# A change to a kernel

A Trainium2 kernel in raw Bass. Each change is traced through the code before it is run; then its result is given, and at the end why.

## The kernel

This version passes the check below. Parts that the changes do not touch are left out, as marked.

~~~python
from contextlib import ExitStack
import numpy as np
import concourse.bass as bass
from concourse import mybir
F32 = mybir.dt.float32
F32R = mybir.dt.float32r
I32 = mybir.dt.int32
ALU = mybir.AluOpType
ACT = mybir.ActivationFunctionType
AX = mybir.AxisListType
P = 128
D = 256
DC = D // P
T = 512
# ... lines 15 to 21 left out
IM = DI // P
# ... lines 23 to 25 left out
LN_EXP = "natural_log_exp_and_others"
# ... lines 27 to 35 left out
SA, CA, GA, SB, CB, GB = (DC * i for i in range(6))
def build(nc, a, y_fm, x2_store=None):
    B = a["x_fm"].shape[0] - 1
    ctx = ExitStack()
    with ctx:
        def sb(name, shape, dt=F32):
            return ctx.enter_context(nc.sbuf_tensor(name, shape, dt))
        def sem(name):
            s = ctx.enter_context(nc.semaphore(name))
            sems.append(s)
            return s
# ... lines 47 to 62 left out
        s1 = sb("s1", [P, HM])
        s2 = sb("s2", [P, HM])
        sh1 = sb("sh1", [P, HM])
# ... lines 66 to 72 stand in the diff
        eps = sb("eps", [P, 1])
        mod = [sb(f"mod{i}", [P, 6 * DC, B]) for i in range(2)]
        m0 = sb("m0", [P, 6 * DC])
# ... lines 76 to 84 left out
        with nc.sbuf_tensor("xp", [P, IM, T], F32) as xp:
# ... lines 86 to 97 left out
        with nc.sbuf_tensor("room", [P, 19968], F32) as room:
# ... lines 99 to 101 left out
        hb = sb("hb", [P, 8, T])
# ... lines 103 to 110 left out
        REST = 7168
# ... lines 112 to 114 left out
        acc = part(5120, IM, T)
        k_ver = part(REST, 2, DC, T)
        q_ver = part(REST + 2048, 2, DC, T)
# ... lines 118 to 122 left out
        qk_rs = part(REST + 15360, 2, T)
# ... lines 124 to 127 left out
        z_s = part(REST + 16384, IM, T)
# ... lines 129 to 138 left out
        def bank(i):
            return ps[:, i, :]
        loaded = sem("loaded")
        set_pe, set_act, set_dve, set_pool = (sem(f"set_{e}") for e in ("pe", "act", "dve", "pool"))
        x_loaded = sem("x_loaded")
        stored = sem("stored")
        mod_ready = sem("mod_ready")
        ln_mean, ln_cent, ln_sq, ln_var, ln_log, ln_rstd, ln_norm, ln_out = (
# ... lines 147 to 153 stand in the diff
            sem(n) for n in ("o_copied", "o_summed", "o_inverted", "o_spread", "o_turned", "o_normed", "att_out", "att_added"))
        w_loaded = [sem(f"w_loaded{i}") for i in range(3)]
        rest_loaded = [sem(f"rest_loaded{i}") for i in range(2)]
        hi_stored = [sem(f"hi_stored{i}") for i in range(3)]
        lo_stored = [sem(f"lo_stored{i}") for i in range(2)]
        stage_loaded = [sem(f"stage_loaded{i}") for i in range(3)]
        w_rounded, w_split, w_measured, flag_turned = (sem(n) for n in ("w_rounded", "w_split", "w_measured", "flag_turned"))
        up_done, gate_ready, gated_up, up_rounded, mid_done, gelu_done, hid_split, ffn_added = (
            sem(n) for n in ("up_done", "gate_ready", "gated_up", "up_rounded", "mid_done", "gelu_done", "hid_split", "ffn_added"))
        h_rounded, h_split, att_in = (sem(n) for n in ("h_rounded", "h_split", "att_in"))
        xp_done, xp_copied, xd_done, xd_copied, xd_split, dt_done, dt_min, dt_exp, dt_log, dt_ready, u_ready, acc_init = (
            sem(n) for n in ("xp_done", "xp_copied", "xd_done", "xd_copied", "xd_split", "dt_done", "dt_min", "dt_exp", "dt_log",
                             "dt_ready", "u_ready", "acc_init"))
        b_spread, c_spread, a_ready, b_ready, scanned, y_ready, acc_done = (
            sem(n) for n in ("b_spread", "c_spread", "a_ready", "b_ready", "scanned", "y_ready", "acc_done"))
        tail_cols, tail_b, tail_c, tail_a, tail_u, tail_scanned, tail_y, tail_acc = (
            sem(n) for n in ("tail_cols", "tail_b", "tail_c", "tail_a", "tail_u", "tail_scanned", "tail_y", "tail_acc"))
        z_done, z_ready, gated, out_done, out_added = (sem(n) for n in ("z_done", "z_ready", "gated", "out_done", "out_added"))
        tok_done, tok_copied, quantised, back_done, back_copied, ff_done, ff_added, out_ready, rotated = (
            sem(n) for n in ("tok_done", "tok_copied", "quantised", "back_done", "back_copied", "ff_done", "ff_added", "out_ready", "rotated"))
# ... lines 174 to 189 left out
        def dve_scale(dve, k):
            dve.wait_ge(ln_rstd, k)
            dve.tensor_tensor(ln_x[:, :, :], ln_x[:, :, :], bcast_c(ln_s[:, 1, :]), ALU.mult).then_inc(ln_norm, 1)
# ... lines 193 to 197 left out
        def act_rstd(act, k, bk):
            act.wait_ge(ln_var, k)
            act.activation(ln_s[:, 0, :], bank(bk), ACT.Ln, bias=eps[:, 0:1]).then_inc(ln_log, 1)
            act.wait_ge(ln_log, k)
            act.activation(ln_s[:, 1, :], ln_s[:, 0, :], ACT.Exp, scale=-0.5).then_inc(ln_rstd, 1)
        def act_affine(act, dst, k, m, scale, shift):
            act.wait_ge(ln_norm, k)
            for c in range(DC):
                act.activation(dst[:, c, :], ln_x[:, c, :], ACT.Identity, bias=m[:, shift + c:shift + c + 1],
                               scale=m[:, scale + c:scale + c + 1]).then_inc(ln_out, 1)
        QN = 13
        Q_POOL = (3, 12)
        def quant(eng, rows, G, own, n, i):
# ... lines 211 to 231 left out
            elif i == 9:
                ins = eng.scalar_tensor_tensor(t2, t2, 16.0, p2, ALU.mult, ALU.is_ge)
            elif i == 10:
                ins = eng.scalar_tensor_tensor(t2, t2, 0.125, p2, ALU.mult, ALU.mult)
            elif i == 11:
                ins = eng.tensor_tensor(t1, t1, t2, ALU.subtract)
            else:
                ins = eng.tensor_tensor(rows, t1, q_sc[:, 0:G, None].to_broadcast([P, G, QB]), ALU.mult)
# ... lines 240 to 248 left out
        grp = part(REST + 400, DC * 2 * D // HS)
        ffw = part(REST + 1024, DC * D // QB, QB)
        tmp_g = part(REST + 1536, 2 * 2 * DC * B)
# ... lines 252 to 258 stand in the diff
            n_set = len(SETUP_LOADS) + 10
            @block.sync
            def _(sp):
# ... lines 262 to 276 left out
            def _(act):
                act.wait_ge(loaded, 16 * n_set)
                act.activation(c_s, c_in, ACT.Silu).then_inc(set_act, 1)
                act.activation(a_neg[:, :, :].rearrange("p a b -> p (a b)"), a_log, ACT.Exp).then_inc(set_act, 1)
# ... lines 281 to 289 left out
            def _(pe):
# ... lines 291 to 298 left out
                pe.wait_ge(set_dve, QN)
# ... lines 300 to 308 left out
            def _(dve):
                dve.wait_ge(loaded, 16 * n_set)
                for i in range(QN):
                    quant(dve, ffw, DC * D // QB, set_dve, 0, i)
                w_h = wqk[:, :, :].rearrange("p c (h s) -> p (c h) s", s=HS)
                G = DC * 2 * D // HS
                dve.tensor_reduce(grp, w_h, AX.X, ALU.add).then_inc(set_dve, 1)
                dve.wait_ge(set_dve, QN + 1)
                dve.tensor_scalar(grp, grp, 1.0 / HS, None, ALU.mult).then_inc(set_dve, 1)
                dve.wait_ge(set_dve, QN + 2)
                dve.tensor_tensor(w_h, w_h, grp[:, :, None].to_broadcast([P, G, HS]), ALU.subtract).then_inc(set_dve, 1)
                for p in range(2):
                    dve.tensor_scalar(qkw[:, 4 * p:4 * p + 2], qk_in[:, 0:2], pair_cols[:, p:p + 1], 1.0 / float(np.sqrt(HS)),
                                      ALU.mult, ALU.mult).then_inc(set_dve, 1)
                    dve.tensor_scalar(qkw[:, 4 * p + 2:4 * p + 4], qk_in[:, 2:4], pair_cols[:, p:p + 1], None, ALU.mult).then_inc(set_dve, 1)
                dve.wait_ge(set_dve, QN + 7)
                for p in range(2):
# ... lines 326 to 332 stand in the diff
                        v = mod[i][:, at:at + DC, :]
                        dve.tensor_scalar(v, v, 1.0, None, ALU.add).then_inc(set_dve, 1)
                        n += 1
                    for j, at in enumerate((GA, GB)):
                        v = mod[i][:, at:at + DC, :].rearrange("p a b -> p (a b)")
                        t = tmp_g[:, j * DC * B:(j + 1) * DC * B]
                        dve.tensor_scalar(t, v, 0.0, 2.0, ALU.is_ge, ALU.mult).then_inc(set_dve, 1)
                        dve.scalar_tensor_tensor(v, v, -1.0, v, ALU.mult, ALU.max).then_inc(set_dve, 1)
                        n += 2
                        dve.wait_ge(set_dve, n)
                        dve.tensor_scalar(v, v, 0.25, None, ALU.max).then_inc(set_dve, 1)
                        n += 1
                        dve.wait_ge(set_dve, n)
# ... lines 346 to 352 stand in the diff
        stage = part(0, 3, HM * P)
        def split_sync(sp):
            for t in range(FT + 2):
# ... lines 356 to 405 left out
        def part_a(b, att, fin, pre, ks, first=False):
# ... lines 407 to 409 left out
            def pair_of(v, h):
                return v[:, 2 * h:2 * h + 2, :]
            with nc.Block() as block:
# ... lines 413 to 423 left out
                def _(pool):
                    def clear():
                        if fin:
                            pool.memset(hb[:, 4:8, :].rearrange("p (a b) t -> p a b t", b=2)[:, :, 1, 0:1], 0.0).then_inc(tail_cols, 1)
                        if att:
                            pool.memset(v_pad.rearrange("p a b c -> p (a b c)"), 0.0).then_inc(pads_clear, 1)
                            pool.memset(row_max.rearrange("p a b c -> p (a b c)"), 0.0).then_inc(pads_clear, 1)
                            pool.wait_ge(pads_clear, 1)
                            pool.memset(v_pad[:, :, :, HS:HS + 1], 1.0).then_inc(ones_set, 1)
                    def causal_probs(quad, u):
                        if att:
# ... lines 435 to 438 left out
                    def spread_sums(quad):
                        if att:
                            pool.wait_ge(o_inverted, quad + 1)
                            if quad >= 1:
                                pool.wait_ge(o_turned, quad)
                            pool.tensor_copy(o_rep.rearrange("p t (g r) -> p (t g) r", r=32),
                                             o_rec[:, :, None].to_broadcast([P, TT * 4, 32])).then_inc(o_spread, 1)
                    def tail_add(j):
                        if fin:
                            for h in range(2):
                                pool.wait_ge(tail_y, IM * j + 2 * h + 2)
# ... lines 450 to 462 stand in the diff
                    clear()
                    tail_add(0)
                    tail_add(1)
                    causal_probs(0, 0)
                    tail_add(2)
# ... lines 468 to 481 stand in the diff
                    quant_at(0, 12)
                    spread_sums(2)
# ... lines 484 to 490 left out
                def _(pe):
                    def pre_mean():
                        if pre:
                            pe_mean(pe, xb, k_pre, FB)
                    def pre_var():
                        if pre:
                            pe_var(pe, k_pre, FA)
                    def tail_spread(which, j):
                        if fin:
                            if which == 1:
                                pe.wait_ge(tail_u, IM * (j + 1))
                            elif j >= 1:
                                pe.wait_ge(tail_y, IM * j)
                            row = which * NS + NS - TAIL + j
                            pe.matmul(bank(SPREAD), bc_sel[:, row:row + 1].to_broadcast([P, P]), bc_parts[:, :], start=True,
                                      stop=True).then_inc((tail_b, tail_c)[which], 1)
# ... lines 507 to 515 left out
                    def head_var(i):
                        if att:
                            pe.wait_ge(qk_squared, i + 1)
                            if i >= 2:
                                pe.wait_ge(qk_normed, i - 1)
# ... lines 521 to 531 left out
                    def gate_in(m):
                        if fin:
                            if m >= 2:
                                pe.wait_ge(z_ready, m - 1)
# ... lines 536 to 541 left out
                    def in_proj(m):
                        if pre:
# ... lines 544 to 546 left out
                            elif fin:
                                pe.wait_ge(z_ready, 3 + m)
# ... lines 549 to 551 left out
                    def x_proj():
                        if pre:
                            pe.wait_ge(xp_copied, IM)
                            for m in range(IM):
                                mm = pe.matmul(bank(FB), wxp[:, m, :], xp[:, m, :], start=(m == 0), stop=(m == IM - 1))
                            mm.then_inc(xd_done, 1)
                    def dt_proj(m):
                        if pre:
# ... lines 560 to 562 left out
                            if m >= 2:
                                pe.wait_ge(dt_min, m - 1)
                            pe.matmul(bank((FA, FB)[m % 2]), wdt[:, m * P:(m + 1) * P], x_dbl, start=True, stop=True).then_inc(dt_done, 1)
                    def out_proj(m):
                        if fin:
                            pe.wait_ge(gated, IM)
                            if pre:
                                pe.wait_ge(dt_min, 3 + m)
                            for k in range(IM):
                                mm = pe.matmul(bank((FA, FB)[m]), wout[:, k, m * P:(m + 1) * P], acc[:, k, :], start=(k == 0), stop=(k == IM - 1))
                            mm.then_inc(out_done, 1)
# ... lines 574 to 588 left out
                    def fin_back(pair):
                        if fin:
                            pe.wait_ge(quantised, QN * (pair + 1))
                            rows = xd_rows[:, pair, :, :].rearrange("p a b -> p (a b)")
                            for c in range(DC):
                                for t in range(2):
                                    mm = pe.transpose(bank((FA, FB)[pair])[:, c * BACK_N + t * P:c * BACK_N + (t + 1) * P],
                                                      rows[:, t * D + c * P:t * D + (c + 1) * P], ident[:, :])
                            mm.then_inc(back_done, 1)
                    def fin_ff(m):
                        if fin:
                            pe.wait_ge(back_copied, 2)
                            for c in range(DC):
                                mm = pe.matmul(bank((FA, FB)[m]), wdq[:, c, m * P:(m + 1) * P], xd_t[:, c, :], start=(c == 0), stop=(c == DC - 1))
                            mm.then_inc(ff_done, 1)
                    def scores(quad, u):
                        if not att:
                            return
# ... lines 607 to 613 stand in the diff
                            pe.wait_ge(q_shifted, quad)
                        else:
                            pe.wait_ge(exp_done, 3 * (quad - 1) + u)
                        for i, at in S_GROUPS[u]:
                            w = (i + 1) * P
                            for g in range(4):
                                r = slice(32 * g, 32 * g + 32)
                                pe.matmul(bank(g)[:, at:at + w], q_ver[r, p, c, i * P:(i + 1) * P], k_ver[r, p, c, 0:w], start=True, stop=False)
# ... lines 622 to 624 left out
                    def turn_max(quad):
                        if att:
# ... lines 627 to 648 left out
                    def values(quad, u):
# ... lines 650 to 652 left out
                        if u == 0:
                            if quad >= 1:
                                pe.wait_ge(o_normed, quad)
                            else:
                                pe.wait_ge(v_copied, 2)
                                pe.wait_ge(ones_set, 1)
# ... lines 659 to 706 left out
                    tail_spread(1, 1)
                    scores(0, 2)
                    turn_max(0)
                    tail_spread(0, 2)
# ... lines 711 to 714 left out
                    tail_spread(1, 2)
# ... lines 716 to 718 left out
                    tail_spread(0, 3)
                    values(0, 0)
                    scores_turned(0, 1)
# ... lines 722 to 727 stand in the diff
                    turn_max(1)
                    values(0, 2)
                    scores(2, 0)
# ... lines 731 to 781 left out
                def _(act):
# ... lines 783 to 786 left out
                    def att_norm():
                        if att:
                            act.wait_ge(mod_ready, 1)
                            for c in range(DC):
                                act.activation(h_ln[:, c, :], ln_x[:, c, :], ACT.Identity, bias=m0[:, SA + c:SA + c + 1],
                                               scale=m0[:, CA + c:CA + c + 1]).then_inc(att_in, 1)
                    def tail_decay(j, *ms):
                        if fin:
                            for m in ms:
                                if j >= 1:
                                    act.wait_ge(tail_scanned, IM * (j - 1) + 2 * (m // 2) + 2)
                                n = NS - TAIL + j
                                act.activation(hb[:, 4 + m, m % 2:T], dt[:, m, m % 2:T], ACT.Identity, bias=1.0,
                                               scale=a_neg[:, m, n:n + 1]).then_inc(tail_a, 1)
                    def pre_square():
                        if pre:
                            act_square(act, k_pre)
                    def pre_rstd():
                        if pre:
                            act_rstd(act, k_pre, FA)
                    def pre_affine():
                        if pre:
                            if fin:
                                act.wait_ge(z_done, IM)
                            act_affine(act, h3, k_pre, m1, CA, SA)
                    def square(i):
                        if att:
# ... lines 814 to 816 left out
                            act.activation(qk_sq[:, i % 2, :], bank(i), ACT.Square, scale=1.0 / float(np.sqrt(HS))).then_inc(qk_squared, 1)
                    def head_rstd(i):
                        if att:
# ... lines 820 to 829 stand in the diff
                            act.wait_ge(pads_clear, 1)
                            act.activation(v_pad[:, 2 * half:2 * half + 2, :, 0:HS], bank(4).rearrange("p (t h d) -> p t h d", t=2, d=HS),
                                           ACT.Copy).then_inc(v_copied, 1)
                    def gate_silu():
                        if fin:
                            for m in range(IM):
                                act.wait_ge(z_done, m + 1)
                                act.activation(z_s[:, m, :], bank((FB, FA)[m % 2]), ACT.Silu).then_inc(z_ready, 1)
                            act.preload_act_table_set(LN_EXP)
                    def copy_xp(m):
                        if pre:
                            act.wait_ge(xp_done, m + 1)
                            act.activation(xp[:, m, :], bank((FB, FA)[m % 2]), ACT.Copy).then_inc(xp_copied, 1)
                    def copy_xd():
# ... lines 844 to 858 stand in the diff
                        if att:
                            act.wait_ge(st_done, 3 * quad + u + 1)
                            if quad >= 1:
                                act.wait_ge(pv_done, 3 * (quad - 1) + u + 1)
                            act.activation(probs[u], ps[:, 0:4, 0:G_WIDTH[u]], ACT.Exp).then_inc(exp_done, 1)
                    def copy_out(quad):
# ... lines 865 to 870 stand in the diff
                    def fin_rstd():
                        if fin:
                            act_rstd(act, k_fin, FB)
# ... lines 874 to 876 left out
                    def fin_rows(pair):
                        if fin:
                            act.wait_ge(tok_done, pair + 1)
                            act.activation(xd_rows[:, pair, :, :].rearrange("p a b -> p (a b)"), bank((FA, FB)[pair]), ACT.Copy).then_inc(tok_copied, 1)
                    def fin_cols():
                        if fin:
                            act.wait_ge(back_done, 2)
                            for pair in range(2):
                                act.activation(xd_t[:, :, pair * BACK_N:(pair + 1) * BACK_N], bank((FA, FB)[pair]).rearrange("p (c t) -> p c t", c=DC),
                                               ACT.Copy).then_inc(back_copied, 1)
                    def fin_bias(m):
                        if fin:
                            act.wait_ge(ff_added, m + 1)
                            act.activation(xc[:, m, :], xc[:, m, :], ACT.Identity, bias=gbias[:, m:m + 1]).then_inc(out_ready, 1)
                    att_norm()
                    act.preload_act_table_set(LN_EXP)
                    tail_decay(0, 0, 1, 2, 3)
                    pre_square()
                    square(0)
                    square(1)
                    head_rstd(0)
# ... lines 898 to 906 stand in the diff
                    copy_v(1)
                    gate_silu()
                    split(4, 5)
                    tail_decay(2, 0, 1, 2, 3)
                    pre_affine()
                    copy_xp(0)
                    copy_xp(1)
                    exp_probs(0, 0)
                    split(6, 7)
                    tail_decay(3, 0, 1)
# ... lines 917 to 922 stand in the diff
                    split(10, 11)
                    copy_xd()
# ... lines 925 to 930 stand in the diff
                    exp_probs(1, 2)
                    split(16, 17)
# ... lines 933 to 942 left out
                    exp_probs(2, 2)
                    copy_out(2)
# ... lines 945 to 950 stand in the diff
                    fin_bias(1)
                @block.vector
                def _(dve):
# ... lines 954 to 957 left out
                    def pick_mod():
                        n = 0
                        picks = [(att, m0, 0, b), (pre, m1, 1, b - 1), (fin, m2, 1, b - 2)]
# ... lines 961 to 966 left out
                        if att:
                            dve.tensor_tensor(g3[:, :], m0[:, GB:GB + DC], s3[:, :], ALU.mult).then_inc(mod_ready, 1)
                            n += 1
                        if fin:
                            dve.tensor_tensor(gbias[:, :], m2[:, GB:GB + DC], ffb[:, :], ALU.mult).then_inc(mod_ready, 1)
# ... lines 972 to 975 left out
                    def tail_in(j, h):
                        if fin:
                            dve.wait_ge(tail_b, j + 1)
                            if j >= 1:
                                dve.wait_ge(tail_acc, IM * (j - 1) + 2 * h + 2)
                            dve.tensor_tensor(pair_of(hb, h), pair_of(u, h), spread(), ALU.mult).then_inc(tail_u, 2)
                    def tail_scan(j, h):
                        if fin:
                            if j == 0:
                                dve.wait_ge(tail_cols, 1)
                            dve.wait_ge(tail_a, IM * j + 2 * h + 2)
                            dve.wait_ge(tail_u, IM * j + 2 * h + 2)
                            both = pair_of(hb, h).rearrange("p a t -> p (a t)")
                            dve.tensor_tensor_scan(both, pair_of(hb, 2 + h).rearrange("p a t -> p (a t)"), both, 0.0, ALU.mult,
                                                   ALU.add).then_inc(tail_scanned, 2)
                    def tail_out(j, h):
                        if fin:
                            dve.wait_ge(tail_c, j + 1)
                            dve.wait_ge(tail_scanned, IM * j + 2 * h + 2)
                            dve.tensor_tensor(pair_of(hb, h), pair_of(hb, h), spread(), ALU.mult).then_inc(tail_y, 2)
                    def pre_centre():
                        if pre:
                            if att:
                                dve.wait_ge(att_in, DC)
                            dve_centre(dve, xb, k_pre, FB)
                    def pre_scale():
                        if pre:
                            dve_scale(dve, k_pre)
                    def normalise(i):
                        if att:
                            rs = qk_rs[:, i % 2, :]
# ... lines 1007 to 1016 stand in the diff
                            dve.wait_ge(s_done, 3 * quad + u + 1)
                            if quad == 0 and u == 0:
                                dve.wait_ge(pads_clear, 2)
# ... lines 1020 to 1023 left out
                    def shift_q(quad):
                        if att:
                            c, p = quad // 2, quad % 2
                            dve.wait_ge(max_turned, quad + 1)
                            dve.tensor_tensor(q_ver[:, p, c, :], q_ver[:, p, c, :], bank(0), ALU.add).then_inc(q_shifted, 1)
                    def invert(quad):
                        if att:
# ... lines 1031 to 1034 left out
                    def weigh(quad):
                        if att:
                            dve.wait_ge(o_turned, quad + 1)
                            dve.tensor_tensor(o_sb[:, quad, :], o_sb[:, quad, :], bank(4), ALU.mult).then_inc(o_normed, 1)
                    def att_add(m):
                        if att:
                            dve.wait_ge(att_out, m + 1)
                            dve.scalar_tensor_tensor(xa[:, m, :], bank(m), m0[:, GA + m:GA + m + 1], xn[:, m, :], ALU.mult,
                                                     ALU.add).then_inc(att_added, 1)
                    def split_bc():
# ... lines 1045 to 1067 stand in the diff
                            dve.wait_ge(tail_acc, IM * (TAIL - 1) + 2 * (m // 2) + 2)
                            dve.tensor_tensor(acc[:, m, :], acc[:, m, :], z_s[:, m, :], ALU.mult).then_inc(gated, 1)
                    def out_add(m):
                        if fin:
                            dve.wait_ge(out_done, m + 1)
                            dve.scalar_tensor_tensor(xc[:, m, :], bank((FA, FB)[m]), m2[:, GA + m:GA + m + 1], xc[:, m, :], ALU.mult,
                                                     ALU.add).then_inc(out_added, 1)
                    def fin_centre():
                        if fin:
                            dve_centre(dve, xc, k_fin, FA)
# ... lines 1078 to 1086 left out
                    def ff_add(m):
                        if fin:
                            dve.wait_ge(ff_done, m + 1)
                            dve.scalar_tensor_tensor(xc[:, m, :], bank((FA, FB)[m]), m2[:, GB + m:GB + m + 1], xc[:, m, :], ALU.mult,
                                                     ALU.add).then_inc(ff_added, 1)
# ... lines 1092 to 1116 left out
                    tail_out(1, 1)
                    find_max(1, 0)
                    split(6, 7)
                    tail_in(2, 0)
                    tail_in(2, 1)
                    tail_scan(2, 0)
                    tail_scan(2, 1)
                    tail_out(2, 0)
                    find_max(1, 1)
                    split(8, 9)
                    tail_out(2, 1)
                    tail_in(3, 0)
                    tail_scan(3, 0)
                    tail_in(3, 1)
                    find_max(1, 2)
                    split(10, 11)
                    tail_scan(3, 1)
# ... lines 1134 to 1161 stand in the diff
                    split(18, 19)
                    invert(1)
                    weigh(1)
# ... lines 1165 to 1179 left out
                    att_add(0)
                    att_add(1)
        UNITS = 3 * HM + DC
# ... lines 1183 to 1189 stand in the diff
                    return range(2) if i == 0 else range(2, HM)
                return range(min(UNITS, HM + (UNITS - HM) * (i - 2) // of), min(UNITS, HM + (UNITS - HM) * (i - 1) // of))
            def wait_tile_used(sp, r):
# ... lines 1193 to 1196 left out
            with nc.Block() as block:
                @block.sync
                def _(sp):
                    if ffn:
# ... lines 1201 to 1215 left out
                def _(pe):
# ... lines 1217 to 1261 left out
                    if ffn:
# ... lines 1263 to 1266 left out
                    for n in range(NB):
# ... lines 1268 to 1270 left out
                        if scan and n + 1 < NB:
                            pe.wait_ge(b_ready, IM * (n + 1))
                            spread(0, n + 1)
                        for j in todo[len(todo) // 2:]:
                            unit(j)
# ... lines 1276 to 1282 stand in the diff
                        pe_var(pe, k_next, 7)
                @block.scalar
                def _(act):
                    def unit(n):
                        if n < HM:
# ... lines 1288 to 1290 left out
                            act.activation(gate[:, n % 2, :], bank(4 + 2 * (n % 2)), ACT.Silu, scale=s1[:, n:n + 1]).then_inc(gate_ready, 1)
                            if n >= 1:
                                round_up(n - 1)
                        elif n < 3 * HM:
# ... lines 1295 to 1299 left out
                            dst, s = (hid_b, sh1) if m < HM else (hid_a, sh2)
                            for to in (dst[0][:, m % HM, :], full[n % 4]):
                                act.activation(to, bank(4 + m % 4), ACT.Gelu, scale=s[:, m % HM:m % HM + 1]).then_inc(gelu_done, 1)
# ... lines 1303 to 1305 left out
                    def decay(n):
                        for m in range(IM):
# ... lines 1308 to 1310 left out
                            act.activation(a_bar[:, s % 6, :], dt[:, m, :], ACT.Identity, bias=1.0,
                                           scale=a_neg[:, m, n:n + 1]).then_inc(a_ready, 1)
                    if scan:
                        decay(0)
                    if ffn:
# ... lines 1316 to 1319 left out
                        for c in range(DC):
                            for to, signal in ((h_parts[0], h_rounded), (h_ln, ln_out)):
                                act.activation(to[:, c, :], ln_x[:, c, :], ACT.Identity, bias=m0[:, SB + c:SB + c + 1],
                                               scale=m0[:, CB + c:CB + c + 1]).then_inc(signal, 1)
# ... lines 1324 to 1338 left out
                def _(dve):
                    def unit(n):
                        if n < HM:
# ... lines 1342 to 1344 left out
                            dve.scalar_tensor_tensor(full[n % 4], bank(5 + 2 * (n % 2)), s2[:, n:n + 1], gate[:, n % 2, :],
                                                     ALU.mult, ALU.mult).then_inc(gated_up, 1)
                        elif n >= 3 * HM:
                            m = n - 3 * HM
                            dve.wait_ge(mid_done, 2 * HM + m + 1)
                            dve.scalar_tensor_tensor(xa[:, m, :], bank(4 + m), g3[:, m:m + 1], xa[:, m, :], ALU.mult,
                                                     ALU.add).then_inc(ffn_added, 1)
                    def state(n):
                        for half in range(2):
                            pair = (2 * half, 2 * half + 1)
                            dve.wait_ge(b_spread, n + 1)
                            for m in pair:
# ... lines 1357 to 1359 left out
                                dve.tensor_tensor(bank(2 + m % 2), u[:, m, :], bank(0), ALU.mult).then_inc(b_ready, 1)
                            works(n, 3 * half)
                            for m in pair:
# ... lines 1363 to 1367 left out
                                dve.tensor_tensor_scan(hb[:, s % 8, :], a_bar[:, s % 6, :], bank(2 + m % 2), 0.0, ALU.mult,
                                                       ALU.add).then_inc(scanned, 1)
                            works(n, 3 * half + 1)
                            dve.wait_ge(c_spread, n + 1)
                            for m in pair:
                                s = IM * n + m
                                dve.wait_ge(scanned, s + 1)
                                dve.tensor_tensor(hb[:, s % 8, :], hb[:, s % 8, :], bank(1), ALU.mult).then_inc(y_ready, 1)
                            works(n, 3 * half + 2)
                    def works(n, i):
                        if not ffn:
                            return
                        if n == 0 and i == 3:
                            dve_scale(dve, k_ffn)
                        if n == 1:
# ... lines 1383 to 1393 stand in the diff
                    for n in range(NB):
                        if scan:
                            state(n)
# ... lines 1397 to 1400 left out
                def _(pool):
# ... lines 1402 to 1410 left out
                    if ffn:
# ... lines 1412 to 1415 left out
                    for n in range(NB):
                        if scan:
                            for m in range(IM):
# ... lines 1419 to 1422 left out
                                pool.tensor_tensor(acc[:, m, :], acc[:, m, :], hb[:, s % 8, :], ALU.add).then_inc(acc_done, 1)
# ... lines 1424 to 1430 left out
        def one_pass(b, att, fin, pre, has_rest=None):
# ... lines 1432 to 1524 left out
~~~

## The check

Each version is built for the chip and then run in the instruction-level simulator with its race detector on. The run must end, and the outputs must be finite and agree with the reference within bounds. A version can fail by a data race, a semaphore race, a deadlock, NaN or inf, wrong values, a read of memory that it has not written, or a refusal by the build. The simulator fills memory that was never written with NaN and refuses most reads of bytes that still belong to an earlier tile.

## Change 1, to the kernel above

~~~diff
--- before.py
+++ after.py
@@ -66,7 +66,7 @@
         sh2 = sb("sh2", [P, HM])
         s3 = sb("s3", [P, DC])
         ffb = sb("ffb", [P, DC])
-        bdt = sb("bdt", [P, IM])
+        bdt_neg = sb("bdt_neg", [P, IM])
         a_neg = sb("a_neg", [P, IM, NS])
         d_skip = sb("d_skip", [P, IM])
         qkw = sb("qkw", [P, 8])
@@ -147,7 +147,7 @@
             sem(n) for n in ("ln_mean", "ln_cent", "ln_sq", "ln_var", "ln_log", "ln_rstd", "ln_norm", "ln_out"))
         qk_done, v_done, qk_squared, qk_summed, qk_logged, qk_rstd_ready, v_copied, qk_normed = (
             sem(n) for n in ("qk_done", "v_done", "qk_squared", "qk_summed", "qk_logged", "qk_rstd_ready", "v_copied", "qk_normed"))
-        pads_clear, ones_set, ver_ready = (sem(n) for n in ("pads_clear", "ones_set", "ver_ready"))
+        pads_clear, ones_set, ver_even, ver_odd = (sem(n) for n in ("pads_clear", "ones_set", "ver_even", "ver_odd"))
         s_done, max_ready, max_turned, q_shifted, st_done, exp_done, p_masked, pv_done = (
             sem(n) for n in ("s_done", "max_ready", "max_turned", "q_shifted", "st_done", "exp_done", "p_masked", "pv_done"))
         o_copied, o_summed, o_inverted, o_spread, o_turned, o_normed, att_out, att_added = (
@@ -252,7 +252,7 @@
         sel_in = part(REST + 2048, 2 * NS)
         SETUP_LOADS = [(ident, "ident"), (mean_mat, "mean_mat"), (head_mat, "head_mat"), (sum_sel, "sum_sel"), (wqk, "wqk"), (wv, "wv"), (wu, "wu"),
                        (win, "win"), (wxp, "wxp"), (wdt, "wdt"), (wout, "wout"), (s1, "s1"), (s2, "s2"), (sh1, "sh1"),
-                       (sh2, "sh2"), (s3, "s3"), (ffb, "ffb"), (bdt, "bdt"), (d_skip, "d_skip")]
+                       (sh2, "sh2"), (s3, "s3"), (ffb, "ffb"), (bdt_neg, "bdt"), (d_skip, "d_skip")]
         def whole(t):
             return t[tuple(slice(None) for _ in t.shape)]
         with nc.Block() as block:
@@ -326,7 +326,8 @@
                     dve.tensor_tensor(qkw[:, 4 * p + 3:4 * p + 4], qkw[:, 4 * p + 3:4 * p + 4], pair_cols[:, 2 + p:3 + p], ALU.add).then_inc(set_dve, 1)
                 dve.wait_ge(set_act, 2)
                 dve.tensor_scalar(a_neg[:, :, :], a_neg[:, :, :], -1.0, None, ALU.mult).then_inc(set_dve, 1)
-                n = QN + 10
+                dve.tensor_scalar(bdt_neg[:, :], bdt_neg[:, :], -1.0, None, ALU.mult).then_inc(set_dve, 1)
+                n = QN + 11
                 for i in range(2):
                     dve.wait_ge(set_act, 3 + i)
                     for at in (CA, CB):
@@ -346,7 +347,7 @@
                         dve.scalar_tensor_tensor(v, t, -1.0, v, ALU.add, ALU.mult).then_inc(set_dve, 1)
                         n += 1
                         dve.wait_ge(set_dve, n)
-        TAIL = 4
+        TAIL = 6
         SPREAD, FA, FB = 5, 7, 6
         BACK_N = 2 * P
         VAR_BANK = (2, 3, 0, 1)
@@ -450,13 +451,13 @@
                                 if j >= 1:
                                     pool.wait_ge(tail_acc, IM * (j - 1) + 2 * h + 2)
                                 pool.tensor_tensor(pair_of(acc, h), pair_of(acc, h), pair_of(hb, h), ALU.add).then_inc(tail_acc, 2)
-                    def skip(h):
-                        if pre:
+                    def make_u(h):
+                        if pre:
+                            pool.wait_ge(dt_ready, 1)
+                            pool.wait_ge(xp_copied, IM)
                             if fin:
-                                pool.wait_ge(out_done, DC)
-                            for m in (2 * h, 2 * h + 1):
-                                pool.wait_ge(xp_copied, m + 1)
-                                pool.tensor_scalar(acc[:, m, :], xp[:, m, :], d_skip[:, m:m + 1], None, ALU.mult).then_inc(acc_init, 1)
+                                pool.wait_ge(tail_u, IM * TAIL)
+                            pool.tensor_tensor(pair_of(u, h), pair_of(dt, h), pair_of(xp, h), ALU.mult).then_inc(u_ready, 1)
                     def quant_at(pair, i):
                         if fin:
                             quant(pool, xd_rows[:, pair, :, :], PAIR, quantised, QN * pair, i)
@@ -468,14 +469,16 @@
                     causal_probs(0, 1)
                     causal_probs(0, 2)
                     tail_add(3)
+                    tail_add(4)
+                    tail_add(5)
                     causal_probs(1, 0)
                     spread_sums(0)
                     causal_probs(1, 1)
                     causal_probs(1, 2)
-                    skip(0)
+                    make_u(0)
                     spread_sums(1)
                     causal_probs(2, 0)
-                    skip(1)
+                    make_u(1)
                     quant_at(0, 3)
                     causal_probs(2, 1)
                     causal_probs(2, 2)
@@ -607,7 +610,8 @@
                         c, p = quad // 2, quad % 2
                         if quad == 0:
                             if u == 0:
-                                pe.wait_ge(ver_ready, 8)
+                                pe.wait_ge(ver_even, 4)
+                                pe.wait_ge(ver_odd, 4)
                             else:
                                 pe.wait_ge(max_ready, u)
                         elif u == 0:
@@ -722,6 +726,10 @@
                     x_proj()
                     scores(1, 2)
                     tail_spread(1, 3)
+                    tail_spread(0, 4)
+                    tail_spread(1, 4)
+                    tail_spread(0, 5)
+                    tail_spread(1, 5)
                     values(0, 1)
                     scores_turned(0, 2)
                     dt_proj(0)
@@ -820,10 +828,17 @@
                             rs = qk_rs[:, i % 2, :]
                             act.wait_ge(qk_summed, i + 1)
                             if i >= 2:
-                                act.wait_ge(ver_ready, 2 * (i - 1))
+                                act.wait_ge(ver_even, i - 1)
+                                act.wait_ge(ver_odd, i - 1)
                             act.activation(rs, bank(VAR_BANK[i]), ACT.Ln, bias=eps[:, 0:1]).then_inc(qk_logged, 1)
                             act.wait_ge(qk_logged, i + 1)
                             act.activation(rs, rs, ACT.Exp, scale=-0.5).then_inc(qk_rstd_ready, 1)
+                    def odd_version(i):
+                        if att:
+                            w = 4 + 2 * (i % 2)
+                            act.wait_ge(qk_normed, i + 1)
+                            act.activation((q_ver, k_ver)[i % 2][:, 1, i // 2, :], qk_rs[:, i % 2, :], ACT.Identity, bias=qkw[:, w + 1:w + 2],
+                                           scale=qkw[:, w:w + 1]).then_inc(ver_odd, 1)
                     def copy_v(half):
                         if att:
                             act.wait_ge(v_done, half + 1)
@@ -844,15 +859,22 @@
                         if pre:
                             act.wait_ge(xd_done, 1)
                             if att:
-                                act.wait_ge(ver_ready, 8)
+                                act.wait_ge(ver_even, 4)
+                                act.wait_ge(ver_odd, 4)
                             act.activation(x_dbl, bank(FB), ACT.Copy).then_inc(xd_copied, 1)
                             if fin:
                                 act.wait_ge(tail_c, TAIL)
                             act.activation(bc_parts[:, :], bank(FB), ACT.Copy).then_inc(xd_copied, 1)
+                    def dt_bias(m):
+                        if pre:
+                            act.wait_ge(dt_done, m + 1)
+                            if fin:
+                                act.wait_ge(tail_a, IM * TAIL)
+                            act.activation(dt[:, m, :], bank((FA, FB)[m % 2]), ACT.Relu, bias=bdt_neg[:, m:m + 1], scale=-1.0).then_inc(dt_min, 1)
                     def softplus():
                         if pre:
                             act.wait_ge(dt_min, IM)
-                            act.activation(dt, dt, ACT.Exp).then_inc(dt_exp, 1)
+                            act.activation(dt, dt, ACT.Exp, scale=-1.0).then_inc(dt_exp, 1)
                             act.wait_ge(dt_exp, 1)
                             act.activation(dt, dt, ACT.Ln, bias=1.0).then_inc(dt_log, 1)
                     def exp_probs(quad, u):
@@ -865,6 +887,12 @@
                         if att:
                             act.wait_ge(pv_done, 3 * (quad + 1))
                             act.activation(o_sb[:, quad, :], bank(4), ACT.Copy).then_inc(o_copied, 1)
+                    def skip(m):
+                        if pre:
+                            if fin:
+                                act.wait_ge(out_done, DC)
+                            act.wait_ge(xp_copied, m + 1)
+                            act.activation(acc[:, m, :], xp[:, m, :], ACT.Identity, scale=d_skip[:, m:m + 1]).then_inc(acc_init, 1)
                     def fin_square():
                         if fin:
                             act_square(act, k_fin)
@@ -898,9 +926,13 @@
                     head_rstd(1)
                     square(2)
                     square(3)
+                    odd_version(0)
+                    odd_version(1)
                     head_rstd(2)
                     head_rstd(3)
                     pre_rstd()
+                    odd_version(2)
+                    odd_version(3)
                     copy_v(0)
                     split(0, 1, 2, 3)
                     tail_decay(1, 0, 1, 2, 3)
@@ -917,6 +949,10 @@
                     copy_xp(2)
                     copy_xp(3)
                     tail_decay(3, 2, 3)
+                    tail_decay(4, 0, 1)
+                    tail_decay(4, 2, 3)
+                    tail_decay(5, 0, 1)
+                    tail_decay(5, 2, 3)
                     exp_probs(0, 1)
                     split(8, 9)
                     exp_probs(0, 2)
@@ -925,6 +961,10 @@
                     copy_out(0)
                     exp_probs(1, 0)
                     split(12, 13)
+                    dt_bias(0)
+                    dt_bias(1)
+                    dt_bias(2)
+                    dt_bias(3)
                     softplus()
                     exp_probs(1, 1)
                     split(14, 15)
@@ -945,6 +985,10 @@
                     exp_probs(3, 0)
                     exp_probs(3, 1)
                     exp_probs(3, 2)
+                    skip(0)
+                    skip(1)
+                    skip(2)
+                    skip(3)
                     copy_out(3)
                     fin_cols()
                     fin_bias(0)
@@ -1007,10 +1051,9 @@
                             dve.wait_ge(qk_rstd_ready, i + 1)
                             dve.tensor_tensor(rs, bank(i), rs, ALU.mult).then_inc(qk_normed, 1)
                             dve.wait_ge(qk_normed, i + 1)
-                            for p in range(2):
-                                w = 4 * p + 2 * (i % 2)
-                                dve.tensor_scalar((q_ver, k_ver)[i % 2][:, p, i // 2, :], rs, qkw[:, w:w + 1], qkw[:, w + 1:w + 2],
-                                                  ALU.mult, ALU.add).then_inc(ver_ready, 1)
+                            w = 2 * (i % 2)
+                            dve.tensor_scalar((q_ver, k_ver)[i % 2][:, 0, i // 2, :], rs, qkw[:, w:w + 1], qkw[:, w + 1:w + 2],
+                                              ALU.mult, ALU.add).then_inc(ver_even, 1)
                     def find_max(quad, u):
                         if att:
                             p = quad % 2
@@ -1045,23 +1088,10 @@
                         if pre:
                             dve.wait_ge(xd_copied, 2)
                             dve.tensor_tensor(bc_parts[BC2:P, :], bank(FB)[BC2:P, :], bc_parts[BC2:P, :].bitcast(F32), ALU.subtract).then_inc(xd_split, 1)
-                    def dt_bias(m):
-                        if pre:
-                            dve.wait_ge(dt_done, m + 1)
-                            if fin:
-                                dve.wait_ge(tail_a, IM * TAIL)
-                            dve.tensor_scalar(dt[:, m, :], bank((FA, FB)[m % 2]), bdt[:, m:m + 1], 0.0, ALU.add, ALU.min).then_inc(dt_min, 1)
                     def clip_dt():
                         if pre:
                             dve.wait_ge(dt_log, 1)
                             dve.tensor_scalar(dt, dt, 0.001, 0.1, ALU.max, ALU.min).then_inc(dt_ready, 1)
-                    def make_u(h):
-                        if pre:
-                            dve.wait_ge(dt_ready, 1)
-                            dve.wait_ge(xp_copied, IM)
-                            if fin:
-                                dve.wait_ge(tail_u, IM * TAIL)
-                            dve.tensor_tensor(pair_of(u, h), pair_of(dt, h), pair_of(xp, h), ALU.mult).then_inc(u_ready, 1)
                     def gate_out(m):
                         if fin:
                             dve.wait_ge(z_ready, m + 1)
@@ -1134,28 +1164,34 @@
                     tail_out(3, 0)
                     shift_q(1)
                     tail_out(3, 1)
+                    tail_in(4, 0)
+                    tail_in(4, 1)
+                    tail_scan(4, 0)
+                    tail_scan(4, 1)
+                    tail_out(4, 0)
+                    tail_out(4, 1)
+                    tail_in(5, 0)
+                    tail_in(5, 1)
+                    tail_scan(5, 0)
+                    tail_scan(5, 1)
+                    tail_out(5, 0)
+                    tail_out(5, 1)
                     split_bc()
                     find_max(2, 0)
                     split(12, 13)
-                    dt_bias(0)
                     gate_out(0)
                     gate_out(1)
-                    dt_bias(1)
-                    dt_bias(2)
                     gate_out(2)
                     gate_out(3)
-                    dt_bias(3)
                     invert(0)
                     find_max(2, 1)
                     split(14, 15)
                     out_add(0)
                     clip_dt()
                     weigh(0)
-                    make_u(0)
                     find_max(2, 2)
                     split(16, 17)
                     out_add(1)
-                    make_u(1)
                     shift_q(2)
                     fin_centre()
                     find_max(3, 0)
@@ -1183,7 +1219,7 @@
         NB = NS - TAIL
         def part_b(b, ffn, scan, k_ffn, k_next, has_rest):
             def shares(n):
-                i, of = n, NB - 4
+                i, of = n, NB - 3
                 if not ffn:
                     return ()
                 if i < 2:
@@ -1276,7 +1312,7 @@
                         if scan and n + 1 < NB:
                             pe.wait_ge(y_ready, IM * (n + 1))
                             spread(1, n + 1)
-                        if ffn and n == NB - 3:
+                        if ffn and n == NB - 2:
                             pe.wait_ge(x_loaded, 16)
                             pe_mean(pe, xn, k_next, 6)
                     if ffn:
@@ -1383,11 +1419,11 @@
                             unit(i)
                         if n == 2 and i < HM - 6:
                             unit(i + 6)
-                        if n == NB - 2 and i == 4:
+                        if n == NB - 1 and i == 1:
                             for j in range(3 * HM, UNITS):
                                 unit(j)
                             dve_centre(dve, xn, k_next, 6)
-                        if n == NB - 1 and i == 2:
+                        if n == NB - 1 and i == 5:
                             dve_scale(dve, k_next)
                     if ffn:
                         dve_centre(dve, xa, k_ffn, 4)
~~~

### Trace

1. Hunks in diff order.
- `bdt` becomes `bdt_neg`, same shape `[P, IM]`; SETUP_LOADS loads it from "bdt".
- `ver_ready` is split into `ver_even` and `ver_odd`.
- Setup DVE gains a negation of `bdt_neg`, and `n` becomes QN + 11.
- TAIL goes from 4 to 6.
- Pool loses `skip`, gains `make_u`, `tail_add(4)` and `tail_add(5)`.
- PE scores wait on both version semaphores; PE gains `tail_spread(0,4)`, `(1,4)`, `(0,5)`, `(1,5)` before `values(0, 1)`.
- ACT gains `odd_version`, `dt_bias`, `skip` and `tail_decay(4..5)`; softplus Exp takes scale=-1.0.
- DVE loses the odd version, `dt_bias` and `make_u`; it gains tail steps 4 and 5 after `tail_out(3, 1)`.
- part_b: NB = NS - 6, shares over NB - 3, and the tail points of PE and DVE move.

2. Is the bias right? `bdt_neg` is loaded under its new name, counted by `len(SETUP_LOADS)`, and DVE waits `loaded, 16 * n_set` before its first instruction. The negation adds one increment. Old count: QN, +3 for the group work, then the qkw instructions and `a_neg` give QN + 10; one more gives QN + 11. The following `dve.wait_ge(set_dve, n)` targets rise with it. ACT computes relu(-x - b), which equals -min(x + b, 0), and `Exp, scale=-1.0` gives exp(min(x + b, 0)). The values agree with the old path.

3. Version semaphores. For i = 0..3, DVE raises `ver_even` by 1 and ACT raises `ver_odd` by 1, so PE's wait for 4 and 4 equals the old 8. One writer per semaphore keeps each count unambiguous. For `head_rstd(2)`, ACT waits both at 1; `odd_version(0)` and `(1)` stand before it on ACT, so its own count can be reached. `odd_version(1)` reads qkw columns w = 6 and 7, the same as 4*1 + 2*1. `qk_rs[:, 0]` is overwritten by Ln only after both readers of i = 0 signal. This holds.

4. dt_bias on ACT. It waits `dt_done, m + 1`, and the PE's `dt_proj(m)` for m >= 2 waits `dt_min, m - 1`. ACT issues m = 0 and 1 first, so `dt_min` reaches 1 and 2 and the projections proceed. Softplus stood at the same place waiting `dt_min, IM`, so this part of ACT's order asks nothing later of PE than before. Operands: ScalarE may read PSUM and write SBUF, and takes a [P,1] bias.

5. make_u and skip. `pair_of` is defined at part_a level, so Pool can call it; `u`, `dt` and `xp` are SBUF. Pool waits `dt_ready`, `xp_copied` and `tail_u, IM * TAIL` = 24 with IM = 4. ACT's skip waits `out_done, DC` before overwriting `acc`, and reads `xp` after `xp_copied`. No waiter on `acc_init` is printed.

6. Now the six tail steps, taking an `att` and `fin` pass. IM = 4. PE's spread waits are:
- `tail_spread(1, j)`: `tail_u >= 4 * (j + 1)`.
- `tail_spread(0, j)`, j >= 1: `tail_y >= 4 * j`, because bank SPREAD is reused.

First added trip, j = 4: which DVE instruction brings `tail_y` to 16? Each `tail_out(j, h)` adds 2, so `tail_out(3, 0)` brings 14 and `tail_out(3, 1)` brings 16.

7. Can DVE reach `tail_out(3, 1)`? Its queue reads `tail_scan(3, 1)`, `tail_out(3, 0)`, `shift_q(1)`, `tail_out(3, 1)`. `shift_q(1)` has `dve.wait_ge(max_turned, quad + 1)`, that is 2. Quad 0's turn gives 1; the second comes from `turn_max(1)` on PE. The increment inside `turn_max` is left out, but the wait's count quad + 1 fits one per quad.

8. Where is `turn_max(1)` on PE? The order is `scores(1, 2)`, `tail_spread(1, 3)`, `tail_spread(0, 4)`, `tail_spread(1, 4)`, `tail_spread(0, 5)`, `tail_spread(1, 5)`, `values(0, 1)`, `scores_turned(0, 2)`, `dt_proj(0)`, `turn_max(1)`. A wait on PE's stream holds everything behind it; the queue's reordering covers only LDWEIGHTS. So PE at `tail_spread(0, 4)` waits for `tail_y` 16, DVE at `shift_q(1)` waits for `max_turned` 2, and PE supplies that only after its own wait. That closes a cycle.

9. Did the old code have it? The last spread was `tail_spread(1, 3)`, waiting `tail_u >= 16`. `tail_in(3, 1)` supplies that and stands before `find_max(1, 2)` and `shift_q(1)`. So no cycle existed, and the new one comes from the added lines alone.

10. A second path supports it. ACT now has `tail_decay(5, 0, 1)` before `exp_probs(0, 1)`. It waits `tail_scanned >= 4 * 4 + 2` = 18, from `tail_scan(4, 0)`, which is behind `shift_q(1)` on DVE. `values(0, 1)` on PE, ahead of `turn_max(1)`, needs the probabilities of `exp_probs(0, 1)`. Its exact wait is partly left out, but `exp_done` feeds it. Moving PE's spreads alone would not remove this dependence.

11. Does an att and fin pass occur? `picks` uses b for att, b - 1 for pre and b - 2 for fin, so they coincide once B is at least 3. The value of B and the body of `one_pass` are left out. In a pass without att, `shift_q` is empty and DVE proceeds; the cycle vanishes there. The elaborate interleaving of `tail_*` with attention has purpose only where they coincide.

12. part_b, briefly. With `of = NB - 3`, the share at n = NB - 2 ends at HM + (UNITS - HM), so all units are issued by then; `pe_mean` follows at n == NB - 2 and DVE's centre at NB - 1. The last units are consumed at NB - 1, i = 1, before the scale at i = 5. Nothing certain fails here from the printed lines.

13. Weighing. The steps on versions, bias and skip close. The PE/DVE cycle is certain on every schedule of a pass with att and fin, and occurs before any output of that pass could be compared. No race found is met earlier. The forecast is a hang, with the unseen batch count as the main doubt.

Verdict before the run: it deadlocks (chance of passing: 4 in 100).

### Result

The version deadlocked.

~~~text
DeadlockException: Deadlock detected!
simulate(): machine quiescent with 54 timeline(s) still parked — deadlock:
  core 0 I-10163: parked on SemWait { wait: SyncWait { sync_type: semaphore, id: 211, ant_name: Some("out_ready"), wait_mode: sem_ge_imm, wait_value: Some(2), wait_reg: None }, receive_overhead_ns: 0 }
  core 0 I-5506: parked on SemWait { wait: SyncWait { sync_type: semaphore, id: 133, ant_name: Some("exp_done"), wait_mode: sem_ge_imm, wait_value: Some(2), wait_reg: None }, receive_overhead_ns: 35 }
  core 0 I-5756: parked on SemWait { wait: SyncWait { sync_type: semaphore, id: 133, ant_name: Some("exp_done"), wait_mode: sem_ge_imm, wait_value: Some(2), wait_reg: None }, receive_overhead_ns: 29 }
[cut]
~~~

## Trying a fix

The shown part of the cut message has two waits for `exp_done` 2. `scores(1, 2)` on PE computes 3 * 0 + 2 = 2; the other is likely Pool's `causal_probs(0, 1)`. `exp_probs(0, 1)` supplies it, but ACT first meets the added `tail_decay(4, 2, 3)`, waiting `tail_scanned` 12 + 2 + 2 = 16. `tail_scan(3, 1)` stands on DVE behind `find_max(1, 2)`, which needs `scores(1, 2)`. This cycle closes before those of steps 8 and 10. The shown `out_ready` 2 is downstream. The decays must follow `exp_probs(0, 2)`, and step 8's cycle needs mending too: spreads after `scores_turned(0, 2)`, DVE's tail before `shift_q(1)`. Moving the spreads behind `turn_max(1)` instead would leave decay 5 dependent on `dt_proj(0)`, which likely needs `copy_xd`.

~~~diff
--- before.py
+++ after.py
@@ -727,10 +727,10 @@
                     scores(1, 2)
                     tail_spread(1, 3)
+                    values(0, 1)
+                    scores_turned(0, 2)
                     tail_spread(0, 4)
                     tail_spread(1, 4)
                     tail_spread(0, 5)
                     tail_spread(1, 5)
-                    values(0, 1)
-                    scores_turned(0, 2)
                     dt_proj(0)
                     turn_max(1)
@@ -950,12 +950,12 @@
                     copy_xp(3)
                     tail_decay(3, 2, 3)
+                    exp_probs(0, 1)
+                    split(8, 9)
+                    exp_probs(0, 2)
+                    split(10, 11)
                     tail_decay(4, 0, 1)
                     tail_decay(4, 2, 3)
                     tail_decay(5, 0, 1)
                     tail_decay(5, 2, 3)
-                    exp_probs(0, 1)
-                    split(8, 9)
-                    exp_probs(0, 2)
-                    split(10, 11)
                     copy_xd()
                     copy_out(0)
@@ -1163,5 +1163,4 @@
                     tail_scan(3, 1)
                     tail_out(3, 0)
-                    shift_q(1)
                     tail_out(3, 1)
                     tail_in(4, 0)
@@ -1177,4 +1176,5 @@
                     tail_out(5, 0)
                     tail_out(5, 1)
+                    shift_q(1)
                     split_bc()
                     find_max(2, 0)
~~~

After the move, `exp_probs(0, 2)` and `causal_probs(0, 2)` need nothing from trips 4 and 5. These trips then need only each other and `tail_add(3)`, and they finish before `copy_xd`, `dt_proj(0)`, `turn_max(1)` and `shift_q(1)`. No semaphore total changes. `scores(2, 0)` waits `q_shifted` 2, so it also follows the last tail read. The risk is in left-out waits and in the change's other moves, such as `make_u` on Pool or the later part_b points. Chance of passing: 77 in 100.

The patched version passed the check.

The run confirms that the att and fin pass ends with six tail steps and right values; the patched version was not run on a chip. The patch cures these cycles, but `shift_q(1)` now waits behind the tail. No hunk was tested alone. "The decays must follow `exp_probs(0, 2)`" holds for the decays of trip 5, through `tail_add(3)` behind `causal_probs(0, 2)`, whose wait is left out; of those of trip 4, printed lines put only `tail_decay(4, 2, 3)` behind `exp_probs(0, 1)`. "These trips then need only each other and `tail_add(3)`" is false: `tail_decay(4, 2, 3)` also needs `tail_scan(3, 1)`, and `tail_spread(0, 4)` needs `tail_out(3, 1)`. "They finish before `copy_xd`" is false: it needs `tail_c` 6, not `tail_out(5, 1)`.

## Why change 1 failed

The rule comes from the code: what an engine waits for holds back every call behind it, so a supplier must not itself depend on a later call of the waiting engine. Before the change, ACT's last decay ahead of `exp_probs(0, 1)` was `tail_decay(3, 2, 3)`. It needs 12, from `tail_scan(2, 1)`, which stands ahead of `find_max(1, 2)`. A chip would hang too (not run): the Trainium skill's page on debugging hangs lists unsatisfiable semaphore waits as a cause.

The trace in hindsight. The forecast of a hang was right, but the trace names a wrong first cycle. Step 10 came nearest, yet chose `tail_decay(5, 0, 1)` at 18; ACT stops one call earlier, at `tail_decay(4, 2, 3)`.

Step 8's "PE at `tail_spread(0, 4)` waits for `tail_y` 16" is false: PE stops before it, at `scores(1, 2)`. Its "DVE at `shift_q(1)`" is false too: DVE stops at `find_max(1, 2)`. Step 13's "The PE/DVE cycle is certain on every schedule" fails likewise, since it is never reached.

That cycle would remain if only the ACT decays moved (not run); the patched version also moves PE's spreads and `shift_q(1)`. Steps 7 and 10 leaned on left-out lines. The result fits the att and fin overlap doubted in step 11.

To carry over. When iterations are added to a pipeline interleaved over in-order engine queues, compute each added wait's count, find the instruction that supplies it, and follow everything ahead of that instruction back to the waiting engine, starting from the earliest added call on each queue.
